# A change to a kernel

A Trainium2 kernel in Tile. Each change is traced through the code before it is run; then its result is given, and at the end why.

## The kernel

This version passes the check below.

~~~python
import math
from contextlib import ExitStack
import numpy as np
import concourse.bass as bass
import concourse.tile as tile
from concourse import mybir
F32 = mybir.dt.float32
FR = mybir.dt.float32r
BF = mybir.dt.bfloat16
HP = mybir.dt.float16
I32 = mybir.dt.int32
AF = mybir.ActivationFunctionType
ALU = mybir.AluOpType
AX = mybir.AxisListType
PSUM = bass.MemoryType.PSUM
DRAM = bass.MemoryType.DRAM
NB, S, D = 128, 64, 128
T = NB * S
CB = 8
CT = CB * S
NCH = NB // CB
ST = 2 * CT
NPAIR = 28
ROW = 132
DUMP = 8 * 128
QSC = 16.0
BIG = 60000.0
def constants():
    p = np.arange(128)
    q32 = p % 32
    eye = np.eye(128, dtype=np.float32)
    f, h = {}, {}
    f["ident"] = eye
    f["rsel"] = q32[:, None] == q32[None, :]
    f["rexp"] = (p[:, None] // 32) == np.arange(4)[None, :]
    f["negi"] = -eye
    f["rev"] = (8 - np.arange(8))[None, :] * np.ones((128, 1))
    f["iota"] = p[:, None]
    pr = [(a, b) for a in range(8) for b in range(a + 1, 8)]
    f["elo"] = np.array([a for a, b in pr])[None, :] * np.ones((128, 1))
    f["ehi"] = np.array([b for a, b in pr])[None, :] * np.ones((128, 1))
    f["inv"] = np.full((128, 128), 1.0 / 128.0)
    r = np.arange(128)
    f["osel"] = ((r % 16)[:, None] == np.arange(16)[None, :]) & (r[:, None] < 48)
    f["pc3"] = np.stack([(r >= 1), (r >= 2)], 1)
    f["pc"] = np.stack([(r >= 16), (r >= 32)], 1)
    same = (p[:, None] // 32) == (p[None, :] // 32)
    tri = q32[:, None] > q32[None, :]
    h["fdiag"] = np.where(same & tri, -BIG, 0.0)
    h["irep"] = np.where(q32[:, None] == (np.arange(512)[None, :] % 32), BIG, 0.0)
    kk = np.arange(CT)[None, :] % 64
    k32 = np.arange(32)
    h2 = {}
    h2["frep"] = np.tile(np.where(k32[:, None] > k32[None, :], -BIG, 0.0), (1, CT // 32))
    h2["krep"] = np.where(kk - 32 == k32[:, None], BIG, 0.0)
    h["lstr"] = p[:, None] < p[None, :]
    h["ones"] = np.ones((128, 128))
    off, packs = {}, {}
    for nm, d, dt in (("cf", f, np.float32), ("ch", h, np.float16), ("cm", h2, np.float16)):
        o = 0
        for k, v in d.items():
            off[k] = (nm, o, v.shape[1])
            o += v.shape[1]
        packs[nm] = np.ascontiguousarray(np.concatenate([v.astype(dt) for v in d.values()], 1))
    i = np.zeros((128, 64 + 8), np.int32)
    i[:, :64] = np.arange(64)[None, :] * 128 + p[:, None]
    i[:, 64:] = T + np.arange(8)[None, :] * 128 + p[:, None]
    packs["ci"] = i
    return packs, off
PACKS, OFF = constants()
CENT = np.eye(128, dtype=np.float32) - np.float32(1.0 / 128.0)
OPT = {}
class K:
    def __init__(s, ctx, tc, A, nch):
        s.ctx, s.tc, s.nc, s.A, s.nch = ctx, tc, tc.nc, A, nch
        e = ctx.enter_context
        s.cp = e(tc.tile_pool(name="cp", bufs=1))
        s.dr = e(tc.tile_pool(name="dr", bufs=2, space=DRAM))
        s.steps = {}
        s.st = {c: {} for c in range(nch)}
        s.sx = {e: {} for e in range(nch // 2)}
        s.mvs, s.kins = {}, {}
    def at(s, n, f):
        s.steps.setdefault(n, []).append(f)
    def const(s, n):
        if n == "cent":
            return s.w3[:, 2]
        nm, o, w = OFF[n]
        return s.packs[nm][:, o:o + w]
    def masks(s, i):
        fr, kr = OFF["frep"], OFF["krep"]
        q = s.nc.scalar.dma_start if i == 0 else (lambda a, b: s.sync(a, b, 0))
        q(s.Kx[i][96:128].rearrange("p a b t -> p (a b) t"),
                    s.A["cm"][:, kr[1]:kr[1] + kr[2]].unsqueeze(1).to_broadcast([32, 16, CT]))
        q(s.Qs[i][96:128], s.A["cm"][:, fr[1]:fr[1] + fr[2]].unsqueeze(1).to_broadcast([32, 4, CT]))
    def setup(s):
        nc, A, cp, tp = s.nc, s.A, s.cp, s.tp
        s.Qs, s.Kx, s.Vx, s.oh = [], [], [], []
        for i in range(2):
            s.Qs.append(s.kp.tile([128, 4, CT], HP, tag=f"Qs{i}", name=f"Qs{i}"))
            s.Kx.append(s.kp.tile([128, 4, 4, CT], HP, tag=f"Kx{i}", name=f"Kx{i}"))
            s.Vx.append(s.kp.tile([128, 2 * CB, 4, 36], F32, tag=f"Vx{i}", name=f"Vx{i}"))
            s.oh.append(s.kp.tile([48, 16, 32], BF, tag=f"oh{i}", name=f"oh{i}"))
        s.packs = {}
        s.w3 = cp.tile([128, 3, 128], F32, name="w3s")
        s.packs["cf"] = cp.tile([128, PACKS["cf"].shape[1]], F32, name="cf")
        s.packs["ch"] = cp.tile([128, PACKS["ch"].shape[1]], HP, name="ch")
        s.wts = cp.tile([128, 3, 128], F32, name="wts3")
        s.wv, s.wo, s.wop = s.wts[:, 0], s.wts[:, 1], s.wts[:, 2]
        mi = tp.tile([128, 256], I32, name="mi")
        g2 = tp.tile([128, 2], F32, name="g2")
        m3 = tp.tile([48, 8, 32], I32, name="m3")
        s.load_c(0, 1)
        nc.scalar.dma_start(s.w3, A["wqk"].rearrange("w p d -> p w d"))
        s.load_c(0, 2)
        s.load_x(0)
        s.masks(0)
        nc.sync.dma_start(s.wts, A["wvo"].rearrange("w p d -> p w d"))
        nc.sync.dma_start(s.packs["cf"], A["cf"])
        nc.sync.dma_start(s.packs["ch"], A["ch"])
        nc.sync.dma_start(mi, A["maskT"])
        nc.sync.dma_start(g2, A["g2"])
        nc.sync.dma_start(m3, A["mask3"])
        kv = s.Kx[0].rearrange("p a b t -> p (a b t)").bitcast(F32)
        nc.vector.memset(kv[0:96, 0:2560], 0.0)
        nc.gpsimd.memset(kv[0:96, 2560:4096], 0.0)
        s.vinit(0)
        s.wqc = cp.tile([128, 128], F32, name="wqc")
        s.proj(0, "k")
        s.qkout(0, "k")
        wps = s.po.tile([128, 512], F32, tag="po", name="wps")
        nc.tensor.matmul(wps[:, :128], s.w3[:, 2], s.w3[:, 0], start=True, stop=True)
        nc.vector.tensor_copy(s.wqc, wps[:, :128])
        s.proj(0, "q")
        s.qkout(0, "q")
        s.kin(0)
        s.qin(0)
        s.vproj(0)
        s.vout(0)
        s.vin(0)
        for R in range(4):
            s.stats1(0, R)
        s.rstd(-2)
        s.scale(0)
        s.negb = cp.tile([128, 128], FR, name="negb")
        nc.vector.tensor_copy(s.negb, s.const("negi"))
        s.nm = cp.tile([128, 256], F32, name="nm")
        nc.vector.tensor_scalar(s.nm, mi, 0.0, 1.0 / (math.sqrt(8.0) * QSC * QSC), ALU.is_equal, ALU.mult)
        s.scale2(0)
        s.tg = cp.tile([128, 2], F32, name="tg")
        nc.scalar.activation(s.tg, g2, AF.Tanh)
        s.ones3 = cp.tile([3, 128], BF, name="ones3")
        nc.vector.memset(s.ones3, 1.0)
        s.mf = cp.tile([48, 8, 32], F32, name="mf")
        nc.vector.tensor_scalar(s.mf, m3, 0.0, None, ALU.not_equal)
        s.meanfix(0)
    def vinit(s, i):
        s.nc.gpsimd.memset(s.Vx[i], 0.0)
        for g in range(4):
            s.nc.gpsimd.memset(s.Vx[i][g * 32:g * 32 + 32, :, g, 32:36], 1.0)
    def setup2(s):
        nc = s.nc
        s.masks(1)
        kv = s.Kx[1].rearrange("p a b t -> p (a b t)").bitcast(F32)
        with s.tc.issue_after(s.rx0):
            nc.gpsimd.memset(kv[0:96], 0.0)
            s.vinit(1)
    def load_c(s, c, part=3):
        st = s.st[c]
        for i, (n, a) in enumerate((("cT", "ctxT"), ("xT", "xT"))):
            if part >> i & 1:
                st[n] = s.io.tile([128, CT], F32, tag=n, name=f"{n}{c}")
                s.sync(st[n], s.A[a][:, c * CT:(c + 1) * CT], c - 3)
    def sync(s, dst, src, after=None):
        k = max([a for a in s.kins if after is not None and a <= max(after, 0)], default=None)
        with (ExitStack() if k is None else s.tc.issue_after(s.kins[k])):
            return s.nc.sync.dma_start(dst, src)
    def load_x(s, e):
        st = s.sx[e]
        st["x"] = s.io.tile([128, 8, 128], F32, tag="x", name=f"x{e}", bufs=3)
        s.sync(st["x"], s.A["x"][e * ST:(e + 1) * ST, :].rearrange("(t p) d -> p t d", p=128), 2 * e - 4)
    def proj(s, c, o):
        nc, st = s.nc, s.st[c]
        n, w = ("xT", s.wqc) if o == "q" else ("cT", s.w3[:, 1])
        oh = st[o + "h"] = s.wk.tile([128, CT], HP, tag=o + "h", name=f"{o}h{c}")
        ol = st[o + "l"] = s.wk.tile([128, CT], HP, tag=o + "l", name=f"{o}l{c}")
        p = s.pp.tile([128, 512], F32, tag="pm", name=f"p{o}{c}")
        nc.tensor.matmul(p, w, st[n], start=True, stop=True)
        f = s.wk.tile([128, 512], F32, tag="pf", name=f"f{o}{c}")
        nc.scalar.activation(f, p, AF.Copy, scale=QSC)
        nc.scalar.activation(oh, p, AF.Copy, scale=QSC)
        (nc.gpsimd if c else nc.vector).tensor_tensor(ol, f, oh, ALU.subtract)
    def vproj(s, c):
        nc, st = s.nc, s.st[c]
        st["v"] = s.wk.tile([128, 4, 128], F32, tag="v", name=f"v{c}")
        p = s.pp.tile([128, 4, 128], F32, tag="pm", name=f"pv{c}")
        for j in range(4):
            nc.tensor.matmul(p[:, j], st["cT"][:, j * 128:(j + 1) * 128], s.wv, start=True, stop=True, skip_group_check=True)
        nc.scalar.copy(st["v"], p)
    def qkout(s, c, o):
        st = s.st[c]
        d = st[o + "d"] = s.dr.tile([4, 3, 32, CT], HP, tag=o + "d", name=f"{o}d{c}")
        for part, n in enumerate("hhl" if o == "q" else "hlh"):
            s.nc.sync.dma_start(d[:, part], st[o + n])
    def vout(s, c):
        st = s.st[c]
        st["vd"] = s.dr.tile([4, 128, 128], F32, tag="vd", name=f"vd{c}")
        s.nc.sync.dma_start(st["vd"].rearrange("t p c -> p t c"), st["v"])
    def kin(s, c):
        kx = s.Kx[c % 2]
        for h in range(4):
            k = s.nc.sync.dma_start(kx[h * 24:h * 24 + 24, :, h, :], s.st[c]["kd"][h].rearrange("a (d g) t -> (a d) g t", g=4))
        s.kins[c] = k.ins
    def qin(s, c):
        s.nc.sync.dma_start(s.Qs[c % 2][0:96], s.st[c]["qd"].rearrange("h a (d g) t -> (h a d) g t", g=4))
    def vin(s, c):
        for g in range(4):
            s.nc.sync.dma_start(s.Vx[c % 2][g * 32:(g + 1) * 32, :, g, 0:32],
                                s.st[c]["vd"].rearrange("t (x k) (g c) -> k (t x) g c", k=32, g=4)[:, :, g, :])
    def mv(s, i):
        if i not in s.mvs:
            s.mvs[i] = s.sm.tile([128, 2, 8, 2], F32, tag="mv", name=f"mv{i}", bufs=3)
        return s.mvs[i]
    def stats1(s, e, R):
        if OPT.get("st1act", 0) and e:
            nc, st = s.nc, s.sx[e]
            if R == 0:
                st["m1"] = s.sm.tile([128, 2, 8], F32, tag="m1", name=f"m1{e}")
            m, sl = st["m1"], slice(R * 2, R * 2 + 2)
            jk = s.sm.tile([128, 128], F32, tag="jk", name=f"jk{e}{R}", bufs=1)
            for t in range(R * 2, R * 2 + 2):
                nc.scalar.activation(jk, st["x"][:, t], AF.Copy, accum_out=m[:, 0, t:t + 1])
            nc.gpsimd.tensor_scalar(m[:, 0, sl], m[:, 0, sl], -1.0 / 128, None, ALU.mult)
            for t in range(R * 2, R * 2 + 2):
                nc.scalar.activation(jk, st["x"][:, t], AF.Square, bias=m[:, 0, t:t + 1], accum_out=m[:, 1, t:t + 1])
            nc.gpsimd.tensor_scalar(s.mv(e - 2)[:, 0, sl, 1], m[:, 1, sl], 1.0 / 128, None, ALU.mult)
            return
        s.stats(s.sx[e]["x"], s.mv(e - 2)[:, 0], R, f"a{e}")
    def stats2(s, e, R):
        s.stats(s.sx[e]["x1"], s.mv(e)[:, 1], R, f"b{e}")
    def stats(s, src, mv, R, nm):
        for j in range(R * 2, R * 2 + 2):
            bn = s.sm.tile([128, 6], F32, tag="bn" + nm[0], name=f"bn{nm}{j}")
            s.nc.vector.bn_stats(bn, src[:, j, :])
            s.nc.vector.bn_aggr(mv[:, j, :], bn)
    def rstd(s, i):
        V = s.nc.vector
        sl = slice(0 if i + 2 < s.nch // 2 else 1, 2 if i >= 0 else 1)
        n = sl.stop - sl.start
        v = s.mv(i)[:, sl, :, 1]
        tl = lambda t, dt=F32: s.sm.tile([128, 2, 8], dt, tag="rs" + t, name=f"rs{t}{i}")[:, sl]
        h, gi, y, a = tl("h"), tl("g", I32), tl("y"), tl("a")
        V.tensor_scalar(h, v, 1e-5, 0.5, ALU.add, ALU.mult)
        V.tensor_scalar(gi, h.bitcast(I32), 1, None, ALU.arith_shift_right)
        V.tensor_scalar(y.bitcast(I32), gi, -1.0, float(0x5F3759DF - 0x400000 - 2**31), ALU.mult, ALU.add)
        for _ in range(3):
            V.tensor_tensor(a, y, y, ALU.mult)
            V.tensor_tensor(a, a, h, ALU.mult)
            V.scalar_tensor_tensor(y, a, 1.5, y, ALU.subtract, ALU.mult)
        if sl.start == 0:
            s.sx[i + 2]["r1"] = y[:, 0]
        if sl.stop == 2:
            s.sx[i]["r2"] = y[:, n - 1]
    def scale(s, e):
        nc, st = s.nc, s.sx[e]
        st["rx"] = s.sm.tile([128, 8, 4], F32, tag="rx", name=f"rx{e}")
        i = nc.gpsimd.tensor_tensor(st["rx"], st["r1"].unsqueeze(2).to_broadcast([128, 8, 4]),
                                s.const("rexp").unsqueeze(1).to_broadcast([128, 8, 4]), ALU.mult)
        if e == 0:
            s.rx0 = i.ins
    def scale2(s, e):
        nc, st = s.nc, s.sx[e]
        p = s.pp.tile([128, 512], F32, tag="pm", name=f"psc{e}")
        nc.tensor.matmul(p[:, :32], s.const("rsel"), st["rx"].rearrange("p a b -> p (a b)"), start=True, stop=True)
        st["sc"] = s.sm.tile([128, 32], F32, tag="sc", name=f"sc{e}")
        nc.vector.tensor_tensor(st["sc"], p[:, :32], s.nm[:, e * 32:(e + 1) * 32], ALU.mult)
    def meanfix(s, c):
        nc, st, sx = s.nc, s.st[c], s.sx[c // 2]
        cs = s.sm.tile([128, 16], F32, tag="cs", name=f"cs{c}")
        (nc.gpsimd if OPT.get("mfp", 0) else nc.vector).tensor_reduce(cs, st["cT"].rearrange("p (a k) -> p a k", k=32), AX.X, ALU.add)
        if c % 2 == 0:
            sx["cd"] = s.sm.tile([128, 16], F32, tag="cd", name=f"cd{c}")
        cv = cs.rearrange("p (b h) -> p b h", h=2)
        nc.gpsimd.tensor_tensor(sx["cd"][:, (c % 2) * 8:(c % 2) * 8 + 8], cv[:, :, 1], cv[:, :, 0], ALU.subtract)
    def meanfix2(s, e):
        nc, st = s.nc, s.sx[e]
        p = s.pp.tile([128, 512], F32, tag="pm", name=f"pmf{e}")
        nc.tensor.matmul(p[:, :16], s.wv, st["cd"], start=True, stop=True)
        st["vm"] = s.sm.tile([128, 3, 16], F32, tag="vm", name=f"vm{e}")
        nc.scalar.activation(st["vm"], p[:, :16].unsqueeze(1).to_broadcast([128, 3, 16]), AF.Copy, scale=1.0 / 64.0)
    def meanfix3(s, e):
        nc, st = s.nc, s.sx[e]
        p2 = s.pp.tile([128, 512], F32, tag="pm", name=f"pmg{e}")
        nc.tensor.matmul(p2[:48, :128], st["vm"].rearrange("p a b -> p (a b)"), s.wo, start=True, stop=True)
        tl = lambda t, dt: s.sm.tile([48, 128], dt, tag=t, name=f"{t}{e}", bufs=1)
        w, h1, t1, h2 = tl("w", F32), tl("h1", BF), tl("t1", F32), tl("h2", BF)
        nc.scalar.copy(w, p2[:48, :128])
        pc = s.const("pc")
        nc.gpsimd.tensor_copy(h1, w)
        nc.gpsimd.tensor_scalar(t1, h1, pc[:48, 0:1], None, ALU.mult)
        nc.gpsimd.tensor_tensor(t1, t1, w, ALU.subtract)
        nc.gpsimd.tensor_copy(h2, t1)
        st["w3"] = s.sm.tile([48, 128], BF, tag="w3", name=f"w3{e}")
        nc.gpsimd.tensor_scalar(w, h2, pc[:48, 1:2], None, ALU.mult)
        nc.gpsimd.tensor_tensor(st["w3"], w, t1, ALU.subtract)
    def onehot(s, e):
        s.nc.gpsimd.tensor_tensor(s.oh[e % 2],
                                  s.const("osel")[:48].unsqueeze(2).to_broadcast([48, 16, 32]),
                                  s.mf[:, e, :].unsqueeze(1).to_broadcast([48, 16, 32]), ALU.mult)
    def unit(s, n):
        return n // 6, (n // 3) % 2, n % 3
    def S_(s, n):
        nc = s.nc
        c, Q, u = s.unit(n)
        st = s.st[c]
        qs, kx = s.Qs[c % 2], s.Kx[c % 2]
        p = s.ps.tile([128, 512], F32, tag="S", name=f"S{n}")
        if u == 0:
            for b in range(4):
                t = (Q * 4 + b) * 64
                for g in range(4):
                    nc.tensor.matmul(p[g * 32:g * 32 + 32, b * 128:b * 128 + 128], qs[0:96, g, t:t + 32],
                                     kx[0:96, g, :, t:t + 32], start=(b == 0), stop=False, skip_group_check=True,
                                     tile_position=(0, g * 32))
            nc.tensor.matmul(p, s.const("fdiag"), s.const("irep"), start=False, stop=False, skip_group_check=True)
        else:
            for bb in range(2):
                t = (Q * 4 + (u - 1) * 2 + bb) * 64
                for g in range(4):
                    nc.tensor.matmul(p[g * 32:g * 32 + 32, bb * 256:bb * 256 + 256], qs[:, g, t + 32:t + 64],
                                     kx[:, g, :, t:t + 64], start=(bb == 0), stop=False, skip_group_check=True,
                                     tile_position=(0, g * 32))
        h = 16 if u == 0 else 8
        mx = s.sm.tile([128, 16], FR, tag="mx", name=f"mx{n}", bufs=4)
        nc.vector.tensor_reduce(mx[:, :h], p.rearrange("p (h k) -> p h k", h=h), AX.X, ALU.max)
        st["S", Q, u] = p, mx
    def X_(s, n):
        nc = s.nc
        c, Q, u = s.unit(n)
        st = s.st[c]
        p, mx = st["S", Q, u]
        h = 16 if u == 0 else 8
        nc.tensor.matmul(p, s.negb, mx[:, :h].unsqueeze(2).to_broadcast([128, h, 512 // h]), start=False, stop=True, skip_group_check=True)
        if u < 2:
            for n in ("E", "T"):
                st[n, Q, u] = s.wk.tile([128, 4, 4, 32 + 32 * u], F32, tag=f"{n}{u}", name=f"{n}{u}{c}_{Q}")
        E = st["E", Q, min(u, 1)]
        for b in (range(4) if u == 0 else range(2 * u - 2, 2 * u)):
            k = (((c % 2) * 2 + Q) * 2 + (u > 0)) * 4 + b
            sc = s.sx[c // 2]["sc"][:, k:k + 1]
            src = p[:, b * 128:(b + 1) * 128] if u == 0 else p[:, (b % 2) * 256:(b % 2 + 1) * 256]
            nc.scalar.activation(E[:, b], src.rearrange("p (h k) -> p h k", h=4), AF.Exp, scale=sc)
    def T_(s, c, Q, u):
        st = s.st[c]
        f = lambda n: st[n, Q, min(u, 1)].rearrange("p a b c -> p (a b c)")[:, max(u - 1, 0) * 512:max(u - 1, 0) * 512 + 512]
        s.nc.vector.transpose(f("T"), f("E"))
    def AV(s, c, Q, hf):
        nc, st = s.nc, s.st[c]
        vx, ET = s.Vx[c % 2], st["T", Q, hf]
        if hf == 0:
            st["a", Q] = s.pa.tile([128, 2, 4, 36], F32, tag="A", name=f"A{c}_{Q}")
        a = st["a", Q]
        for h in range(4):
            for kb in range(hf + 1):
                for b in range(4):
                    v = vx[:, (Q * 4 + b) * 2 + kb].rearrange("p g c -> p (g c)")[:, h::4]
                    nc.tensor.matmul(a[b * 32:b * 32 + 32, hf, h], ET[:, b, h, kb * 32:kb * 32 + 32], v,
                                     start=(hf == 0 and h == 0), stop=(hf == 1 and kb == 1 and h == 3),
                                     skip_group_check=True, tile_position=(0, b * 32))
    def N_(s, e, R):
        nc, sx = s.nc, s.sx[e]
        a = s.st[e * 2 + R // 2]["a", R % 2].rearrange("p t h (g c) -> p (t h g) c", c=9)
        r = s.sm.tile([128, 32], F32, tag="rc", name=f"rc{e}_{R}")
        nc.vector.reciprocal(r, a[:, :, 8])
        sx["An", R] = s.wk.tile([128, 2, 128], F32, tag="An", name=f"An{e}_{R}")
        nc.vector.tensor_tensor(sx["An", R].rearrange("p t (w c) -> p (t w) c", c=8), a[:, :, 0:8],
                                r.unsqueeze(2).to_broadcast([128, 32, 8]), ALU.mult)
    def Y_(s, e, R):
        nc, sx = s.nc, s.sx[e]
        p = sx["po", R] = s.po.tile([128, 4, 128], F32, tag="po", name=f"po{e}_{R}")
        for j in range(2):
            nc.tensor.transpose(p[:, j], sx["An", R][:, j], s.const("ident"))
        sx["AT", R] = s.wk.tile([128, 2, 128], F32, tag="AT", name=f"AT{e}_{R}")
        nc.scalar.copy(sx["AT", R], p[:, 0:2])
    def W_(s, e, R):
        nc, st = s.nc, s.sx[e]
        p = st["po", R]
        for j in range(2):
            nc.tensor.matmul(p[:, 2 + j], st["AT", R][:, j], s.wop, start=(j == 0), stop=(j == 1), skip_group_check=True)
        nc.tensor.matmul(p[:, 2], s.oh[e % 2][:, R * 4:R * 4 + 4].rearrange("p b q -> p (b q)"), st["w3"], start=False, stop=True, skip_group_check=True)
        if R == 0:
            st["x1"] = s.wk.tile([128, 8, 128], F32, tag="x1", name=f"x1{e}", bufs=2)
        sl = slice(R * 2, R * 2 + 2)
        nc.vector.scalar_tensor_tensor(st["x1"][:, sl], p[:, 2:4], s.tg[:, 0:1], st["x"][:, sl], ALU.mult, ALU.add)
    def norm2(s, e):
        nc, st = s.nc, s.sx[e]
        r = st["r2"]
        nb = s.sm.tile([128, 8], F32, tag="nb", name=f"nb{e}")
        nc.vector.scalar_tensor_tensor(nb, s.mv(e)[:, 1, :, 0], -1.0, r, ALU.mult, ALU.mult)
        nc.vector.tensor_scalar(nb, nb, 1.0, None, ALU.add)
        st["rw"] = s.wk.tile([128, 8, ROW], F32, tag="rw", name=f"rw{e}", bufs=3)
        for t in range(8):
            nc.scalar.activation(st["rw"][:, t, 0:128], st["x1"][:, t], AF.Identity, bias=nb[:, t:t + 1], scale=r[:, t:t + 1])
    def xpose(s, e, hf):
        nc, st = s.nc, s.sx[e]
        if hf == 0:
            st["xf"] = s.wk.tile([128, ST], F32, tag="xf", name=f"xf{e}")
        p = s.po.tile([128, 4, 128], F32, tag="po", name=f"pt{e}{hf}")
        for j in range(4):
            nc.tensor.transpose(p[:, j], st["rw"][:, hf * 4 + j, 0:128], s.const("ident"))
        nc.scalar.copy(st["xf"][:, hf * 512:hf * 512 + 512], p.rearrange("p a b -> p (a b)"))
    def logits(s, G, e):
        nc, st = s.nc, s.sx[e]
        i = G.index(e)
        p = s.po.tile([128, 512], F32, tag="po", name=f"pg{e}")
        for t in range(8):
            nc.tensor.matmul(p[:, t * 8:t * 8 + 8], st["xf"][:, t * 128:(t + 1) * 128], s.gw, start=True, stop=True, skip_group_check=True)
        if i == 0:
            s.sx[G[0]]["l"] = s.sm.tile([128, 64 * len(G)], F32, tag="gl", name=f"gl{e}", bufs=2)
        nc.scalar.copy(s.sx[G[0]]["l"][:, i * 64:i * 64 + 64], p[:, :64])
    def gate(s, G):
        e = G[0]
        nc, st = s.nc, s.sx[e]
        V = nc.vector
        nt = 8 * len(G)
        tl = lambda n, w=8 * nt, dt=F32: s.sm.tile([128, w], dt, tag="g" + n, name=f"g{n}{e}", bufs=1)
        v8 = lambda t: t.rearrange("p (t e) -> p t e", e=8)
        b8 = lambda t: t.unsqueeze(2).to_broadcast([128, nt, 8])
        l = st["l"]
        eq, oh1, l2, oh2, dx = tl("eq"), tl("o1"), tl("l2"), tl("o2"), tl("dx", 9 * nt)
        m1, k1, m2, k2 = tl("m1", nt), tl("k1", nt), tl("m2", nt), tl("k2", nt)
        rev = s.const("rev").unsqueeze(1).to_broadcast([128, nt, 8])
        V.tensor_reduce(m1, v8(l), AX.X, ALU.max)
        V.tensor_tensor(v8(eq), v8(l), b8(m1), ALU.is_equal)
        V.tensor_tensor(v8(eq), v8(eq), rev, ALU.mult)
        V.tensor_reduce(k1, v8(eq), AX.X, ALU.max)
        V.tensor_tensor(v8(oh1), v8(eq), b8(k1), ALU.is_equal)
        V.scalar_tensor_tensor(l2, oh1, -1e30, l, ALU.mult, ALU.add)
        V.tensor_reduce(m2, v8(l2), AX.X, ALU.max)
        V.tensor_tensor(v8(eq), v8(l2), b8(m2), ALU.is_equal)
        V.tensor_tensor(v8(eq), v8(eq), rev, ALU.mult)
        V.tensor_reduce(k2, v8(eq), AX.X, ALU.max)
        V.tensor_tensor(v8(oh2), v8(eq), b8(k2), ALU.is_equal)
        V.tensor_tensor(oh1, oh1, oh2, ALU.add)
        V.tensor_tensor(v8(dx[:, :8 * nt]), v8(l), b8(m1), ALU.subtract)
        V.tensor_tensor(dx[:, 8 * nt:], m2, m1, ALU.subtract)
        nc.scalar.activation(dx, dx, AF.Exp)
        z, w2, sw = tl("z", nt), tl("w2", nt), tl("sw", nt)
        V.tensor_reduce(z, v8(dx[:, :8 * nt]), AX.X, ALU.add)
        V.reciprocal(z, z)
        V.tensor_scalar(z, z, s.tg[:, 1:2], None, ALU.mult)
        V.tensor_tensor(w2, z, dx[:, 8 * nt:], ALU.mult)
        V.tensor_tensor(sw, k1, k2, ALU.is_lt)
        V.tensor_tensor(m1, w2, z, ALU.subtract)
        V.tensor_tensor(sw, sw, m1, ALU.mult)
        for i, q in enumerate(G):
            rw, f = s.sx[q]["rw"], slice(i * 8, i * 8 + 8)
            V.tensor_tensor(rw[:, :, 128], z[:, f], sw[:, f], ALU.add)
            V.tensor_tensor(rw[:, :, 129], w2[:, f], sw[:, f], ALU.subtract)
            nc.gpsimd.tensor_copy(rw[:, :, 130].bitcast(I32), s.packs["ci"][:, q * 8:q * 8 + 8])
            nc.gpsimd.memset(rw[:, :, 131], 0.0)
        ph = s.sm.tile([128, nt, NPAIR], HP, tag="ph", name=f"ph{e}")
        m = v8(oh1)
        o = 0
        for a in range(7):
            n = 7 - a
            nc.gpsimd.tensor_tensor(ph[:, :, o:o + n], m[:, :, a + 1:8], m[:, :, a:a + 1].to_broadcast([128, nt, n]), ALU.mult)
            o += n
        st["ph"] = ph
    def route(s, G):
        e, nt = G[0], 8 * len(G)
        nc, st = s.nc, s.sx[e]
        V = nc.vector
        R = s.rt
        ph = st["ph"]
        p = s.po.tile([128, nt + 1, NPAIR], F32, tag="po", name=f"pp{e}")
        one = s.const("ones")
        nc.tensor.matmul(p[:, 1:], one, ph[:, 0:1].to_broadcast([128, nt, NPAIR]), start=True, stop=False, skip_group_check=True)
        for t in range(1, nt):
            nc.tensor.matmul(p[:, t + 1:], one, ph[:, t:t + 1].to_broadcast([128, nt - t, NPAIR]), start=False, stop=False, skip_group_check=True)
        nc.tensor.matmul(p[:, 0:nt], s.const("lstr"), ph, start=False, stop=True, skip_group_check=True)
        pr = s.sm.tile([128, nt + 1, NPAIR], F32, tag="rp", name=f"rp{e}", bufs=1)
        nc.scalar.copy(pr, p)
        p = pr
        tl = lambda n, w=NPAIR, dt=F32: s.sm.tile([128, w], dt, tag="r" + n, name=f"r{n}{e}", bufs=1)
        cn, ov, ni, n = tl("cn"), tl("ov"), tl("ni", dt=I32), tl("n")
        cmc, dab, bc, np_, en = tl("cmc"), tl("dab"), tl("bc"), tl("np"), tl("en")
        V.tensor_tensor(cmc, R["cap"], R["c"], ALU.subtract)
        V.tensor_tensor(cn, R["c"], p[:, nt], ALU.add)
        V.tensor_tensor(ov, p[:, nt], cmc, ALU.subtract)
        V.tensor_scalar(ni, ov, 127.0, 0.0, ALU.add, ALU.max)
        V.tensor_scalar(ni, ni, 7, None, ALU.arith_shift_right)
        V.tensor_copy(n, ni)
        sa, sb = R["sa"], R["sb"]
        V.tensor_copy(sa[:, 16:], n)
        for k in (1, 2, 4, 8, 16):
            V.tensor_tensor(sb[:, 16:], sa[:, 16:], sa[:, 16 - k:16 - k + NPAIR], ALU.add)
            sa, sb = sb, sa
        V.scalar_tensor_tensor(np_, sa[:, 16:], R["na"], n, ALU.add, ALU.subtract)
        bb = tl("bb")
        V.scalar_tensor_tensor(bb, np_, 128.0, R["cap"], ALU.mult, ALU.subtract)
        V.tensor_tensor(dab, R["A"], bb, ALU.subtract)
        V.tensor_tensor(bc, bb, R["c"], ALU.add)
        b8 = lambda t: t.unsqueeze(1).to_broadcast([128, nt, NPAIR])
        ad = s.sm.tile([128, nt, NPAIR], F32, tag="rad", name=f"rad{e}", bufs=1)
        lt = s.sm.tile([128, nt, NPAIR], F32, tag="rlt", name=f"rlt{e}", bufs=1)
        V.tensor_tensor(lt, p[:, 0:nt], b8(cmc), ALU.is_lt)
        V.tensor_tensor(ad, p[:, 0:nt], b8(bc), ALU.add)
        nc.gpsimd.tensor_tensor(lt, lt, b8(dab), ALU.mult)
        nc.gpsimd.tensor_tensor(ad, ad, lt, ALU.add)
        nc.gpsimd.tensor_tensor(ad, ad, ph, ALU.mult)
        sl = tl("sl", nt)
        V.tensor_reduce(sl, ad, AX.X, ALU.add)
        st["slot"] = s.sm.tile([128, nt], I32, tag="slot", name=f"slot{e}")
        V.tensor_copy(st["slot"], sl)
        V.scalar_tensor_tensor(en, n, 0.0, dab, ALU.is_gt, ALU.mult)
        V.tensor_tensor(R["A"], R["A"], en, ALU.subtract)
        V.tensor_tensor(en, np_, n, ALU.add)
        ge = tl("ge")
        V.tensor_scalar(ge, np_, s.const("iota"), None, ALU.is_le)
        V.scalar_tensor_tensor(ge, en, s.const("iota"), ge, ALU.is_gt, ALU.mult)
        V.tensor_tensor(R["own"], R["own"], ge, ALU.add)
        V.tensor_copy(R["c"], cn)
        V.scalar_tensor_tensor(R["cap"], n, 128.0, R["cap"], ALU.mult, ALU.add)
        V.tensor_tensor(R["na"], R["na"], sa[:, 16 + NPAIR - 1:16 + NPAIR], ALU.add)
    def scatter(s, G, e):
        nc, st = s.nc, s.sx[e]
        o = G.index(e) * 8
        slot = s.sx[G[0]]["slot"]
        for t in range(8):
            i = nc.gpsimd.indirect_dma_start(out=s.xb[:, :], out_offset=bass.IndirectOffsetOnAxis(ap=slot[:, o + t:o + t + 1], axis=0),
                                             in_=st["rw"][:, t], in_offset=None)
            s.tc.declare_no_dep(i.ins, group="rows", reason="every token has a slot of its own")
            s.tc.add_to_no_dep_group("rows", i.ins)
    def setup3(s):
        nc, A, cp = s.nc, s.A, s.cp
        s.packs["ci"] = cp.tile([128, 72], I32, name="ci")
        s.sync(s.packs["ci"], A["ci"], 0)
        gw = s.tp.tile([128, 8], F32, name="gwr")
        gb = s.tp.tile([1, 8], F32, name="gbr")
        s.sync(gw, A["gwT"], 0)
        s.sync(gb, A["gate_b"].rearrange("(o n) -> o n", o=1), 0)
        p = s.pp.tile([128, 512], F32, tag="pm", name="pgw")
        nc.tensor.matmul(p[:, :8], s.const("cent"), gw, start=True, stop=False)
        nc.tensor.matmul(p[:, :8], s.const("inv")[0:1], gb, start=False, stop=True)
        s.gw = cp.tile([128, 8], F32, name="gw")
        nc.scalar.copy(s.gw, p[:, :8])
        s.rt = {k: cp.tile([128, w], F32, tag="rt" + k, name="rt" + k)
                for k, w in (("c", NPAIR), ("cap", NPAIR), ("A", NPAIR), ("own", NPAIR), ("na", 1), ("sa", 16 + NPAIR), ("sb", 16 + NPAIR))}
        for t in s.rt.values():
            nc.gpsimd.memset(t, 0.0)
        pad = s.wk.tile([128, 8, ROW], F32, tag="rw", name="pad", bufs=3)
        nc.gpsimd.memset(pad, 0.0)
        nc.gpsimd.tensor_copy(pad[:, :, 130].bitcast(I32), s.packs["ci"][:, 64:72])
        s.NP = (s.nch * CT + NPAIR * 127) // 128
        s.xb = s.dr.tile([s.NP * 128, ROW], F32, name="xb", bufs=1)
        s.pad = pad
    def prefill(s, i):
        if i < s.NP:
            n = min(8, s.NP - i)
            s.sync(s.xb[i * 128:(i + n) * 128].rearrange("(j p) w -> p j w", p=128), s.pad[:, :n], 1 + i // 40)
        else:
            s.sync(s.A["out"][T:T + DUMP].rearrange("(j p) w -> p j w", p=128), s.pad[:, :, 0:128], 2)
    def shared_w(s):
        nc, A, cp = s.nc, s.A, s.cp
        wr = s.wk.tile([128, 512], F32, tag="pf", name="swr")
        br = s.wk.tile([1, 512], F32, tag="sbr", name="sbr", bufs=1)
        b2 = s.sm.tile([48, 128], F32, tag="w", name="sb2f", bufs=1)[0:3]
        s.sw2 = cp.tile([128, 2, 128], F32, name="sw2")
        s.sync(wr, A["ws13T"], 1)
        s.sync(br, A["bs13"], 1)
        s.sync(s.sw2, A["ws2T"].rearrange("(f p) d -> p f d", p=128), 1)
        s.sync(b2, A["bs2"].rearrange("(o n) -> o n", o=1).to_broadcast([3, 128]), 1)
        p = s.pp.tile([128, 512], F32, tag="pm", name="psw")
        nc.tensor.matmul(p, s.const("cent"), wr, start=True, stop=False)
        nc.tensor.matmul(p, s.const("inv")[0:1], br, start=False, stop=True)
        s.swh = cp.tile([128, 512], FR, name="swh")
        s.swl = cp.tile([128, 512], FR, name="swl")
        for m in range(2):
            w = slice(m * 256, m * 256 + 256)
            nc.scalar.activation(s.swh[:, w], p[:, w], AF.Copy, scale=1.0 - 0.5 * m)
            nc.vector.scalar_tensor_tensor(s.swl[:, w], p[:, w], 1.0 - 0.5 * m, s.swh[:, w].bitcast(F32), ALU.mult, ALU.subtract)
        s.sb3 = cp.tile([3, 128], BF, name="sb3")
        h1, t1, h2 = [s.sm.tile([48, 128], d, tag=t, name=f"sb{t}", bufs=1)[0:3] for t, d in (("h1", BF), ("t1", F32), ("h2", BF))]
        pc = s.const("pc3")[0:3]
        nc.vector.tensor_copy(h1, b2)
        nc.vector.scalar_tensor_tensor(t1, h1, pc[:, 0:1], b2, ALU.mult, ALU.subtract)
        nc.vector.tensor_copy(h2, t1)
        nc.vector.scalar_tensor_tensor(s.sb3, h2, pc[:, 1:2], t1, ALU.mult, ALU.subtract)
    def shs(s, e, hf):
        nc, st = s.nc, s.sx[e]
        xs = st["xf"][:, hf * 512:hf * 512 + 512]
        h = st["sh", hf] = s.wk.tile([128, 512], FR, tag="sh", name=f"sh{e}{hf}")
        l = st["sl", hf] = s.wk.tile([128, 512], FR, tag="sl", name=f"sl{e}{hf}")
        nc.scalar.copy(h, xs)
        nc.gpsimd.tensor_tensor(l, xs, h.bitcast(F32), ALU.subtract)
    def sha(s, e, hf, f):
        nc, st = s.nc, s.sx[e]
        h, l = st["sh", hf], st["sl", hf]
        pp = []
        for m in range(2):
            w = slice(m * 256 + f * 128, m * 256 + f * 128 + 128)
            p = s.po.tile([128, 512], F32, tag="po", name=f"sa{e}{hf}{f}{m}")
            nc.tensor.matmul(p, s.swh[:, w], h, start=True, stop=False)
            nc.tensor.matmul(p, s.swh[:, w], l, start=False, stop=False)
            nc.tensor.matmul(p, s.swl[:, w], h, start=False, stop=True)
            pp.append(p)
        a = s.wk.tile([128, 512], F32, tag="sg", name=f"sg{e}{hf}{f}")
        nc.scalar.activation(a, pp[0], AF.Tanh, scale=0.5)
        g = st["hh", hf, f] = s.wk.tile([128, 512], F32, tag=f"hh{f}", name=f"shh{e}{hf}{f}", bufs=1)
        nc.vector.scalar_tensor_tensor(a, a, 1.0, pp[0], ALU.add, ALU.mult)
        nc.scalar.copy(g, pp[1])
        nc.gpsimd.tensor_tensor(g, a, g, ALU.mult)
    def shz(s, e, hf):
        nc, st = s.nc, s.sx[e]
        z = s.po.tile([128, 4, 128], F32, tag="po", name=f"sz{e}{hf}")
        for t in range(4):
            for f in range(2):
                nc.tensor.matmul(z[:, t], st["hh", hf, f][:, t * 128:(t + 1) * 128], s.sw2[:, f], start=(t == 0 and f == 0), stop=False, skip_group_check=True)
        nc.tensor.matmul(z, s.ones3, s.sb3.unsqueeze(1).to_broadcast([3, 4, 128]), start=False, stop=True, skip_group_check=True)
        sl = slice(hf * 4, hf * 4 + 4)
        x1 = st["x1"][:, sl]
        nc.vector.scalar_tensor_tensor(x1, z, s.tg[:, 1:2], x1, ALU.mult, ALU.add)
        c = e * 2 + hf
        nc.sync.dma_start(s.A["out"][c * CT:(c + 1) * CT].rearrange("(t p) d -> p t d", p=128), x1)
    def routed_all(s):
        nc, A, tc = s.nc, s.A, s.tc
        E = mybir.EngineType
        with ExitStack() as x:
            cp = x.enter_context(tc.tile_pool(name="rcp", bufs=1, reuse_waits="tile"))
            wk = x.enter_context(tc.tile_pool(name="rwk", bufs=3, reuse_waits="tile"))
            px = x.enter_context(tc.tile_pool(name="rpx", bufs=2, space=PSUM, reuse_waits="tile"))
            ident = s.const("ident")
            wr = cp.tile([128, 2048], F32, name="rwr")
            br = cp.tile([1, 2048], F32, name="rbr")
            wh = cp.tile([128, 2048], FR, name="rwh")
            wl = cp.tile([128, 2048], FR, name="rwl")
            w2 = cp.tile([128, 1024], F32, name="rw2")
            b2 = cp.tile([128, 1024], F32, name="rb2")
            nc.sync.dma_start(wr, A["w13T"])
            nc.sync.dma_start(br, A["b13"])
            nc.sync.dma_start(w2.rearrange("p (e d) -> p e d", e=8), A["w2T"].rearrange("e p d -> p e d"))
            nc.sync.dma_start(b2, A["b2"].rearrange("(o e) d -> o (e d)", o=1).to_broadcast([128, 1024]))
            for j in range(4):
                w = slice(j * 512, j * 512 + 512)
                p = px.tile([128, 512], F32, tag="a", name=f"prw{j}")
                nc.tensor.matmul(p, s.const("cent"), wr[:, w], start=True, stop=False)
                nc.tensor.matmul(p, s.const("inv")[0:1], br[:, w], start=False, stop=True)
                nc.scalar.copy(wh[:, w], p)
                nc.vector.tensor_tensor(wl[:, w], p, wh[:, w].bitcast(F32), ALU.subtract)
            ep = cp.tile([128, 2], F32, name="rep")
            tmp = cp.tile([128, NPAIR], F32, name="rtmp")
            for j, n in enumerate(("elo", "ehi")):
                nc.vector.tensor_tensor(tmp, s.rt["own"], s.const(n), ALU.mult)
                nc.vector.tensor_reduce(ep[:, j:j + 1], tmp, AX.X, ALU.add)
            p = px.tile([128, 512], F32, tag="x", name="pep", bufs=1)
            for j in range(2):
                nc.tensor.transpose(p[0:1, j * 128:(j + 1) * 128], ep[:, j:j + 1], ident)
            et = cp.tile([1, 128, 2], I32, name="ret")
            nc.vector.tensor_copy(et.rearrange("p i j -> p j i"), p[0:1, :256].rearrange("p (j i) -> p j i", j=2))
            adds = []
            for g in range(0, s.NP, 4):
                n = min(4, s.NP - g)
                pg = wk.tile([128, 4, ROW], F32, tag="pg", name=f"pg{g}")
                nc.sync.dma_start(pg[:, :n], s.xb[g * 128:(g + n) * 128].rearrange("(j p) w -> p j w", p=128))
                _, ee = nc.values_load_multi_w_load_instructions(
                    et[0:1, g:g + n].rearrange("p i j -> p (i j)"), engines=(E.PE, E.DVE), min_val=0, max_val=7,
                    skip_runtime_bounds_check_because="an expert's number, one of eight by construction")
                p = px.tile([128, 4, 128], F32, tag="x", name=f"px{g}", bufs=1)
                for i in range(n):
                    nc.tensor.transpose(p[:, i], pg[:, i, 0:128], ident)
                xh = wk.tile([128, 4, 128], FR, tag="xh", name=f"xh{g}")
                xl = wk.tile([128, 4, 128], FR, tag="xl", name=f"xl{g}")
                nc.scalar.copy(xh[:, :n], p[:, :n])
                nc.vector.tensor_tensor(xl[:, :n], p[:, :n], xh[:, :n].bitcast(F32), ALU.subtract)
                for i in range(n):
                    r, q = pg[:, i], g + i
                    a = px.tile([128, 2, 2, 128], F32, tag="a", name=f"pa{q}")
                    for j in range(2):
                        w = bass.ds(ee[i * 2 + j] * 256, 256)
                        for k, (u, v) in enumerate(((xh, wh), (xl, wh), (xh, wl))):
                            nc.tensor.matmul(a[:, j], u[:, i], v[:, w], start=(k == 0 and j == 0), stop=(k == 2), skip_group_check=True)
                    sg = wk.tile([128, 2, 128], F32, tag="sg", name=f"sg{q}")
                    nc.scalar.activation(sg, a[:, :, 0], AF.Silu)
                    h = wk.tile([128, 2, 128], F32, tag="h", name=f"h{q}")
                    for j in range(2):
                        nc.vector.scalar_tensor_tensor(h[:, j], a[:, j, 1], r[:, 128 + j:129 + j], sg[:, j], ALU.mult, ALU.mult)
                    ht = px.tile([128, 2, 128], F32, tag="ht", name=f"pht{q}")
                    for j in range(2):
                        nc.tensor.transpose(ht[:, j], h[:, j], ident)
                    hs = wk.tile([128, 2, 128], F32, tag="hs", name=f"hs{q}")
                    nc.scalar.copy(hs, ht)
                    y = px.tile([128, 128], F32, tag="y", name=f"py{q}")
                    for j in range(2):
                        nc.tensor.matmul(y, hs[:, j], w2[:, bass.ds(ee[i * 2 + j] * 128, 128)], start=(j == 0), stop=(j == 1))
                    o1 = wk.tile([128, 128], F32, tag="o1", name=f"o1{q}")
                    o2 = wk.tile([128, 128], F32, tag="o2", name=f"o2{q}", bufs=8)
                    nc.vector.scalar_tensor_tensor(o1, b2[:, bass.ds(ee[i * 2] * 128, 128)], r[:, 128:129], y, ALU.mult, ALU.add)
                    nc.vector.scalar_tensor_tensor(o2, b2[:, bass.ds(ee[i * 2 + 1] * 128, 128)], r[:, 129:130], o1, ALU.mult, ALU.add)
                    ins = nc.gpsimd.indirect_dma_start(out=A["out"][:, :], out_offset=bass.IndirectOffsetOnAxis(ap=r[:, 130:131].bitcast(I32), axis=0),
                                                       in_=o2, in_offset=None, compute_op=ALU.add)
                    for z in adds[-7:]:
                        tc.declare_no_dep(ins.ins, z, reason="rows of different tokens")
                    adds.append(ins.ins)
    def plan(s):
        L = lambda f, *a: (lambda: f(*a))
        N = s.nch * 6
        NE = s.nch // 2
        at = s.at
        P = dict(T=2, AV=3, N=3, Y=4, W=5, st=5, rs=6, n2=6, xp=8, lg=9, ga=10, ro=13, sc=15, sh=9, shd=6, f1=3, z=5,
                 S2=-8, S3=4, pf=6, sw=8, x1=-2, lx=22, s1=18, scl=6, oh=2, mf=1,
                 lc=18, pk=12, pq=11, ko=11, qo=10, vp=9, vo=8, mn=8, ki=7, qi=7, vi=4)
        P.update({k: v for k, v in OPT.items() if k in P})
        for n in range(N):
            c, Q, u = s.unit(n)
            at(n, L(s.S_, n))
            at(n + 1, L(s.X_, n))
            at(n + P["T"], L(s.T_, c, Q, u))
            if u != 1:
                at(n + P["AV"], L(s.AV, c, Q, u // 2))
            if u == 2:
                e, R = c // 2, (c % 2) * 2 + Q
                at(n + P["N"], L(s.N_, e, R))
                at(n + P["Y"], L(s.Y_, e, R))
                at(n + P["W"], L(s.W_, e, R))
                at(n + P["st"], L(s.stats2, e, R))
        for e in range(NE):
            b = e * 12 + 11
            at(b + P["rs"], L(s.rstd, e))
            at(b + P["n2"], L(s.norm2, e))
            at(b + P["xp"], L(s.xpose, e, 0))
            at(b + P["xp"], L(s.xpose, e, 1))
            G = [e & ~1, e | 1] if (e | 1) < NE - 2 else [e]
            at(b + P["lg"], L(s.logits, G, e))
            if e == G[-1]:
                at(b + P["ga"], L(s.gate, G))
                at(b + P["ro"], L(s.route, G))
                for q in G:
                    at(b + P["sc"], L(s.scatter, G, q))
            for hf in range(2):
                v = b + P["sh"] + P["shd"] * hf
                at(v, L(s.shs, e, hf))
                at(v + 1, L(s.sha, e, hf, 0))
                at(v + P["f1"], L(s.sha, e, hf, 1))
                at(v + P["z"], L(s.shz, e, hf))
            v = e * 12
            if e:
                at(max(v - P["lx"], P["x1"]), L(s.load_x, e))
                for R in range(4):
                    at(max(v - P["s1"] + R, P["x1"] + 2 + R), L(s.stats1, e, R))
                at(v - P["scl"], L(s.scale, e))
                at(v - P["scl"] + 2, L(s.scale2, e))
                at(v - P["oh"], L(s.onehot, e))
            at(v + P["mf"], L(s.meanfix2, e))
            at(v + P["mf"] + 1, L(s.meanfix3, e))
        if NE > 1:
            at(P["x1"] + 6, L(s.rstd, -1))
        for c in range(1, s.nch):
            v = c * 6
            at(v - P["lc"], L(s.load_c, c))
            at(v - P["pk"], L(s.proj, c, "k"))
            at(v - P["pq"], L(s.proj, c, "q"))
            at(v - P["ko"], L(s.qkout, c, "k"))
            at(v - P["qo"], L(s.qkout, c, "q"))
            at(v - P["vp"], L(s.vproj, c))
            at(v - P["vo"], L(s.vout, c))
            at(v - P["mn"], L(s.meanfix, c))
            at(v - P["ki"], L(s.kin, c))
            at(v - P["qi"], L(s.qin, c))
            at(v - P["vi"], L(s.vin, c))
        at(P["S2"], L(s.setup2))
        at(P["S3"], L(s.setup3))
        NP = (s.nch * CT + NPAIR * 127) // 128
        for k, i in enumerate([*range(0, NP, 8), NP]):
            at(P["pf"] + k, L(s.prefill, i))
        at(P["sw"], L(s.shared_w))
    def run(s):
        with ExitStack() as x:
            e = x.enter_context
            s.ps = e(s.tc.tile_pool(name="ps", bufs=OPT.get("ps", 3), space=PSUM))
            s.pa = e(s.tc.tile_pool(name="pa", bufs=1, space=PSUM))
            s.pp = e(s.tc.tile_pool(name="pp", bufs=1, space=PSUM))
            s.po = e(s.tc.tile_pool(name="po", bufs=OPT.get("po", 3), space=PSUM))
            s.kp = e(s.tc.tile_pool(name="kp", bufs=1))
            s.io = e(s.tc.tile_pool(name="io", bufs=2))
            s.wk = e(s.tc.tile_pool(name="wk", bufs=2))
            s.sm = e(s.tc.tile_pool(name="sm", bufs=2))
            with s.tc.tile_pool(name="tp", bufs=1) as s.tp:
                s.setup()
                s.onehot(0)
                s.plan()
                for n in sorted(s.steps):
                    for f in s.steps[n]:
                        f()
        s.routed_all()
def body(nc, tc, nch=NCH, **A):
    with ExitStack() as ctx:
        K(ctx, tc, A, nch).run()
def layout(i):
    g = {n[7:] if n.startswith("L0_ffn_") else n: np.asarray(v) for n, v in i.items()}
    WQ, WK, WV, WO = [g["L0_xattn_" + n] for n in ("WQ", "WK", "WV", "WO")]
    x, c, m = g["x"].reshape(T, D), g["ctx_1024"].reshape(T, D), g["mask_BxS2_ik0"]
    a = dict(x=x.reshape(32, 4, 2, 32, D).transpose(0, 2, 1, 3, 4).reshape(T, D), xT=x.T, ctxT=c.T, mask=m, maskT=np.tile(m.reshape(8, 4, 4, 2, 32).transpose(4, 0, 1, 3, 2).reshape(32, 256), (4, 1)), mask3=np.tile(m.reshape(8, 16, 64)[:, :, :32].transpose(1, 0, 2), (3, 1, 1)),
             g2=np.tile(np.concatenate([g["g_xattn"], g["g_ffn"]])[None, :], (128, 1)))
    a["wqk"] = np.stack([w.reshape(128, 4, 4, 8).transpose(0, 2, 3, 1).reshape(128, 128) for w in (WQ, WK)] + [CENT])
    o4 = WO.reshape(4, 4, 8, 128)
    a["wvo"] = np.stack([WV.reshape(128, 4, 4, 8).transpose(0, 1, 3, 2).reshape(128, 128),
                         o4.transpose(0, 2, 1, 3).reshape(128, 128), o4.transpose(1, 0, 2, 3).reshape(128, 128)])
    a["gwT"], a["gate_b"] = g["gate_w"].T, g["gate_b"]
    a["ws13T"] = np.concatenate([g["ws1"].T, g["ws3"].T], 1)
    a["bs13"] = np.concatenate([g["bs1"], g["bs3"]])[None, :]
    a["ws2T"], a["bs2"] = g["ws2"].T, g["bs2"]
    a["w13T"] = np.stack([g["w1"], g["w3"]], 1).reshape(2048, 128).T
    a["b13"] = np.stack([g["b1"], g["b3"]], 1).reshape(1, 2048)
    a["w2T"], a["b2"] = g["w2"].transpose(0, 2, 1), g["b2"]
    a = {n: np.ascontiguousarray(v) for n, v in a.items()}
    a.update(PACKS)
    return a
def unlay(o):
    return o[:T].reshape(32, 2, 4, 32, D).transpose(0, 2, 1, 3, 4).reshape(NB, S, D)
def kernel(**inputs):
    import concourse.bacc as bacc
    from concourse.bass_utils import run_bass_kernel_spmd
    nc = bacc.Bacc("TRN2", target_bir_lowering=False, num_devices=1)
    arrays, aps = {}, {}
    for n, v in layout(inputs).items():
        arrays[f"in_{n}_dram"] = v
        aps[n] = nc.dram_tensor(f"in_{n}_dram", v.shape, mybir.dt.from_np(v.dtype), kind="ExternalInput").ap()
    aps["out"] = nc.dram_tensor("out_0_dram", (T + DUMP, D), F32, kind="ExternalOutput").ap()
    with tile.TileContext(nc, schedule_with_timeline_sim=True) as tc:
        body(nc, tc, **aps)
    r = run_bass_kernel_spmd(nc, [arrays], core_ids=[0])
    return unlay(r.results[0]["out_0_dram"])
~~~

## The check

Each version is built for the chip and then run in the instruction-level simulator with its race detector on. The run must end, and the outputs must be finite and agree with the reference within bounds. A version can fail by a data race, a semaphore race, a deadlock, NaN or inf, wrong values, a read of memory that it has not written, or a refusal by the build. The simulator fills memory that was never written with NaN and refuses most reads of bytes that still belong to an earlier tile. Tile gives a tile its slot at its first write; tiles of one tag take their slots in the order in which the code first writes them, while other ready work may be reordered; a deadlock over slots is found when the kernel is built.

## Change 1, to the kernel above

~~~diff
--- before.py
+++ after.py
@@ -587,9 +587,19 @@
         nc.vector.scalar_tensor_tensor(t1, h1, pc[:, 0:1], b2, ALU.mult, ALU.subtract)
         nc.vector.tensor_copy(h2, t1)
         nc.vector.scalar_tensor_tensor(s.sb3, h2, pc[:, 1:2], t1, ALU.mult, ALU.subtract)
+    def park(s, e):
+        st = s.sx[e]
+        for n in ("xf", "x1"):
+            st[n + "d"] = s.dr.tile([128, ST], F32, name=f"{n}d{e}", bufs=1)
+            s.nc.sync.dma_start(st[n + "d"], st[n] if n == "xf" else st[n].rearrange("p a b -> p (a b)"))
+    def unpark(s, e, hf):
+        st, w = s.sx[e], slice(hf * 512, hf * 512 + 512)
+        for n, t in (("xf", "xT"), ("x1", "cT")):
+            st[n, hf] = s.io.tile([128, CT], F32, tag=t, name=f"{n}l{e}{hf}")
+            s.nc.sync.dma_start(st[n, hf], st[n + "d"][:, w])
     def shs(s, e, hf):
         nc, st = s.nc, s.sx[e]
-        xs = st["xf"][:, hf * 512:hf * 512 + 512]
+        xs = st["xf", hf] if ("xf", hf) in st else st["xf"][:, hf * 512:hf * 512 + 512]
         h = st["sh", hf] = s.wk.tile([128, 512], FR, tag="sh", name=f"sh{e}{hf}")
         l = st["sl", hf] = s.wk.tile([128, 512], FR, tag="sl", name=f"sl{e}{hf}")
         nc.scalar.copy(h, xs)
@@ -619,7 +629,7 @@
                 nc.tensor.matmul(z[:, t], st["hh", hf, f][:, t * 128:(t + 1) * 128], s.sw2[:, f], start=(t == 0 and f == 0), stop=False, skip_group_check=True)
         nc.tensor.matmul(z, s.ones3, s.sb3.unsqueeze(1).to_broadcast([3, 4, 128]), start=False, stop=True, skip_group_check=True)
         sl = slice(hf * 4, hf * 4 + 4)
-        x1 = st["x1"][:, sl]
+        x1 = st["x1", hf].rearrange("p (a b) -> p a b", b=128) if ("x1", hf) in st else st["x1"][:, sl]
         nc.vector.scalar_tensor_tensor(x1, z, s.tg[:, 1:2], x1, ALU.mult, ALU.add)
         c = e * 2 + hf
         nc.sync.dma_start(s.A["out"][c * CT:(c + 1) * CT].rearrange("(t p) d -> p t d", p=128), x1)
@@ -707,7 +717,7 @@
         N = s.nch * 6
         NE = s.nch // 2
         at = s.at
-        P = dict(T=2, AV=3, N=3, Y=4, W=5, st=5, rs=6, n2=6, xp=8, lg=9, ga=10, ro=13, sc=15, sh=9, shd=6, f1=3, z=5,
+        P = dict(T=2, AV=3, N=3, Y=4, W=5, st=5, rs=6, n2=6, xp=8, lg=9, ga=10, ro=13, sc=15, sh=9, shd=6, df=2, dd=6, dl=4, trs=0, tn2=0, txp=0, tlg=2, tga=4, tro=8, tsc=12, f1=3, z=5,
                  S2=-8, S3=4, pf=6, sw=8, x1=-2, lx=22, s1=18, scl=6, oh=2, mf=1,
                  lc=18, pk=12, pq=11, ko=11, qo=10, vp=9, vo=8, mn=8, ki=7, qi=7, vi=4)
         P.update({k: v for k, v in OPT.items() if k in P})
@@ -726,19 +736,27 @@
                 at(n + P["st"], L(s.stats2, e, R))
         for e in range(NE):
             b = e * 12 + 11
-            at(b + P["rs"], L(s.rstd, e))
-            at(b + P["n2"], L(s.norm2, e))
-            at(b + P["xp"], L(s.xpose, e, 0))
-            at(b + P["xp"], L(s.xpose, e, 1))
+            lag = (lambda k: P[k]) if e < NE - 1 else (lambda k: P[k] + P["t" + k])
+            at(b + lag("rs"), L(s.rstd, e))
+            at(b + lag("n2"), L(s.norm2, e))
+            at(b + lag("xp"), L(s.xpose, e, 0))
+            at(b + lag("xp"), L(s.xpose, e, 1))
             G = [e & ~1, e | 1] if (e | 1) < NE - 2 else [e]
-            at(b + P["lg"], L(s.logits, G, e))
+            at(b + lag("lg"), L(s.logits, G, e))
             if e == G[-1]:
-                at(b + P["ga"], L(s.gate, G))
-                at(b + P["ro"], L(s.route, G))
+                at(b + lag("ga"), L(s.gate, G))
+                at(b + lag("ro"), L(s.route, G))
                 for q in G:
-                    at(b + P["sc"], L(s.scatter, G, q))
+                    at(b + lag("sc"), L(s.scatter, G, q))
+            lo = NE - 1 - OPT.get("ndef", 3)
             for hf in range(2):
                 v = b + P["sh"] + P["shd"] * hf
+                if e >= lo:
+                    v = NE * 12 - 1 + P["df"] + ((e - lo) * 2 + hf) * P["dd"]
+                    if e < NE - 1:
+                        if hf == 0:
+                            at(b + P["xp"], L(s.park, e))
+                        at(v - P["dl"], L(s.unpark, e, hf))
                 at(v, L(s.shs, e, hf))
                 at(v + 1, L(s.sha, e, hf, 0))
                 at(v + P["f1"], L(s.sha, e, hf, 1))
~~~

### Trace

1. The diff, in order.
- New `park(e)`: two DRAM tiles from `s.dr`, `xfd{e}` and `x1d{e}`, [128,1024] F32, `bufs=1`, no tag; two sync DMAs out of SBUF tags `xf` and `x1`.
- New `unpark(e, hf)`: tiles [128,512] F32 in the `io` tags `xT` and `cT`, filled by sync DMAs from column window `w`.
- `shs`: source becomes `st["xf", hf]` where that key exists.
- `shz`: `x1` becomes the unparked tile viewed as [128,4,128] where the key exists.
- `P`: new keys df, dd, dl, trs, tn2, txp, tlg, tga, tro, tsc.
- `plan`: later steps for the last block's tail, and later steps for the shared expert of blocks e >= lo, with park and unpark.

2. Schedule numbers. nch = 16, so NE = 8 and N = 96. `lo = NE - 1 - 3` = 4. For e >= 4, `v = 95 + 2 + ((e-4)*2+hf)*6`: e4 at 97, 103; e5 at 109, 115; e6 at 121, 127; e7 at 133, 139. Park is at `b + 8`: 67, 79, 91 for e = 4, 5, 6. Unpark is at v-4: 93, 99, 105, 111, 117, 123. e7 is not parked, since `if e < NE - 1` excludes it. `sorted(s.steps)` takes steps up to 144 without a bound.

3. Does `lag` find every key? It builds "t" + rs, n2, xp, lg, ga, ro, sc. All seven are in `P`. Neither lambda's body names `e`, so late binding of `e` does no harm.

4. Is the parked data complete? `xpose(e,0)` and `xpose(e,1)` are appended at the same step before `park(e)`, so both halves of `xf` are written earlier in program order. `x1{e}` gets its last write in `W_(e,3)`, at n+5 with n = 12e+11, that is 12e+16. For e = 4 that is 64, against park at 67. The in-place add of `shz` no longer touches this tile for parked blocks, and `norm2` (12e+17) and `stats2` only read it. The copy is therefore the pre-FFN x1, as the shared path needs.

5. Layout. `x1` viewed as "p (a b)" puts t at columns t*128. Half hf takes columns hf*512 to hf*512+511, i.e. t = hf*4..hf*4+3, matching the old `sl`. The `xf` half is the same slice as before. `shz` views [128,512] as "p (a b) -> p a b" with b=128, giving [128,4,128], the shape of `z` and of the out DMA. The pairings ("xf" in tag xT, "x1" in tag cT) only name storage; each loads from `st[n + "d"]` under its own n.

6. Is the DRAM round trip ordered? Two DMAs on one queue are not ordered by issue; the Trainium skill's DMA page requires the completion semaphore. Here source and target are pool tiles of `s.dr`, so the write by `st[n + "d"]` and the read `st[n + "d"][:, w]` are a tracked RAW pair and a wait is generated. `kd`, `qd` and `vd` take the same route.

7. Could the untagged DRAM tiles share one tag? With a tag guessed from the subscript expression, six tiles would share it. Existing lines `s.packs["cf"] = cp.tile(..., name="cf")` and `s.packs["ch"] = cp.tile(..., name="ch")` are untagged, in a bufs=1 pool, and `cf` lives to the end; `cf` is written before `ch`. They need distinct slots, so an explicit name separates them. The new names `xfd4`, `x1d4`, ... are all distinct. How a default tag is formed is not printed in full, so a little doubt remains here.

8. Slots of `io` (bufs 2 for the tags `xT` and `cT`). The last `load_c(15)` is at 90-18 = 72; its cT is last read by `meanfix(15)` at 82, and xT by `proj(15,"q")` at 79. First unpark is at 93. Numbering unparks k = 0..5: unpark k at 93+6k, `shs` read of the xT tile at 97+6k, `shz` and its out DMA on the cT tile at 102+6k. Unpark k+2 is at 105+6k, after 102+6k. Two slots suffice in program order: k=0 frees before k=2 (102 < 105); middle k=2: 114 < 117; k=3: 120 < 123. No slot wait points forward. Tile size is 2048 B per partition, as for the tag already.

9. Slots of `xf` (bufs 2) and `x1` (bufs 2). xf6 at 91 needs xf4, last read by park at 67 and `logits` at 68. xf7 at 103 needs xf5, read at 79 and 80. xf7 then lives to 139 with no successor. x1_6 is first written at 79 and x1_4 is last read at 67. x1_7 is first written at 91, x1_5 last read at 79. Without parking, deferral would have held these; the park closes that.

10. `hh0`/`hh1` have bufs=1. `shz` k reads at v+5, and the next `sha(...,0)` writes at v+7. Between e3 and e4: e3 hf1 has v = 62, z at 67; the next write is at 98. `sh` and `sl` are last read at v+3, with two slots. All release first.

11. The `po` PSUM tag, bufs 3. A tile spans `Y_` to `W_`: 96 to 97 and 99 to 100 for the last two. Between 96 and 97 `route([6])` takes one tile; W_ precedes the shared-expert work in step 97 by append order. Between 99 and 100 no other po tile is taken, since unit functions are appended first. `sha` needs two tiles, freed by its own activation and DVE reads. At most three are held together. No bank arrangement changes.

12. Last block's tail. rstd 101, norm2 101, xpose 103, logits 95+9+2 = 106, gate 109, route 116, scatter 122. Each producer stays before its consumer. `route([6])` at 96 precedes `route([7])`, so the running `R["c"]` order holds. rw7 is written at 101 after scatter(6) at 98, and no rw tile follows it. `gate([7])` at 109 reuses bufs=1 tags after 93 and 96.

13. Final accumulation. The last `shz` out write is now at 144, still before `routed_all` in program order. The indirect adds on `A["out"]` drop dependences only on `adds[-7:]`, never on the plain out writes. The first add therefore waits for them, and later ones follow on the same Pool queue. `xb` reads still follow every scatter.

14. Space and operands. No SBUF or PSUM tag grows. DRAM grows by six 512 KiB tiles. The new transfers are plain F32 on the sync queue with contiguous rows, which is legal. `shs` and `shz` keep their engines; z is the only PSUM tensor input of the DVE add. The routed pools reuse the closed `io` space under `reuse_waits="tile"`, with the late accesses tracked as tile accesses.

15. Weighing. No fault was found. The riskiest new access is `unpark`'s read of the parked DRAM tile, closed by the tile dependence between `dma_start(st[n + "d"], ...)` and `dma_start(st[n, hf], st[n + "d"][:, w])`. Slot rotation in `io` closes by 102 < 105. The forecast is a pass, with small doubt over default tags and the late tail's scheduling.

Verdict before the run: it passes the check (chance of passing: 88 in 100).

### Result

The version passed the check.

## Why change 1 passed

A near version deadlocked:

~~~text
DeadlockException: Deadlock detected!
Tile xh5_6966 (needed by I-6968, InstDMACopy from kernel.py::600) is waiting for a slot of tag 'x1' of pool 'wk' (bufs=2); all of that tag's slots are held by x17_6448, xh6_6893.
Tile xg5_6965 (needed by I-6967, InstDMACopy from kernel.py::600) is waiting for a slot of tag 'xf' of pool 'wk' (bufs=2); all of that tag's slots are held by xf7_6952, xg6_6892.
If the tiles on a line above must be live at the same time, raise bufs= for their tag or give some of them another tag.
  line 847, in kernel: with tile.TileContext(nc, schedule_with_timeline_sim=True) as tc:
~~~

From that version to this one (the hunks that bear on the fault; one other is left out):

~~~diff
--- before.py
+++ after.py
@@ -593,13 +593,12 @@
             st[n + "d"] = s.dr.tile([128, ST], F32, name=f"{n}d{e}", bufs=1)
             s.nc.sync.dma_start(st[n + "d"], st[n] if n == "xf" else st[n].rearrange("p a b -> p (a b)"))
-    def unpark(s, e):
-        st = s.sx[e]
-        st["xf"] = s.wk.tile([128, ST], F32, tag="xf", name=f"xg{e}")
-        st["x1"] = s.wk.tile([128, 8, 128], F32, tag="x1", name=f"xh{e}", bufs=2)
-        for n in ("xf", "x1"):
-            s.nc.sync.dma_start(st[n] if n == "xf" else st[n].rearrange("p a b -> p (a b)"), st[n + "d"])
+    def unpark(s, e, hf):
+        st, w = s.sx[e], slice(hf * 512, hf * 512 + 512)
+        for n, t in (("xf", "xT"), ("x1", "cT")):
+            st[n, hf] = s.io.tile([128, CT], F32, tag=t, name=f"{n}l{e}{hf}")
+            s.nc.sync.dma_start(st[n, hf], st[n + "d"][:, w])
     def shs(s, e, hf):
         nc, st = s.nc, s.sx[e]
-        xs = st["xf"][:, hf * 512:hf * 512 + 512]
+        xs = st["xf", hf] if ("xf", hf) in st else st["xf"][:, hf * 512:hf * 512 + 512]
         h = st["sh", hf] = s.wk.tile([128, 512], FR, tag="sh", name=f"sh{e}{hf}")
         l = st["sl", hf] = s.wk.tile([128, 512], FR, tag="sl", name=f"sl{e}{hf}")
@@ -719,5 +718,5 @@
         NE = s.nch // 2
         at = s.at
-        P = dict(T=2, AV=3, N=3, Y=4, W=5, st=5, rs=6, n2=6, xp=8, lg=9, ga=10, ro=13, sc=15, sh=9, shd=6, df=2, dd=5, dl=3, f1=3, z=5,
+        P = dict(T=2, AV=3, N=3, Y=4, W=5, st=5, rs=6, n2=6, xp=8, lg=9, ga=10, ro=13, sc=15, sh=9, shd=6, df=2, dd=6, dl=4, trs=0, tn2=0, txp=0, tlg=2, tga=4, tro=8, tsc=12, f1=3, z=5,
                  S2=-8, S3=4, pf=6, sw=8, x1=-2, lx=22, s1=18, scl=6, oh=2, mf=1,
                  lc=18, pk=12, pq=11, ko=11, qo=10, vp=9, vo=8, mn=8, ki=7, qi=7, vi=4)
@@ -738,23 +737,25 @@
         for e in range(NE):
             b = e * 12 + 11
-            at(b + P["rs"], L(s.rstd, e))
-            at(b + P["n2"], L(s.norm2, e))
-            at(b + P["xp"], L(s.xpose, e, 0))
-            at(b + P["xp"], L(s.xpose, e, 1))
+            lag = (lambda k: P[k]) if e < NE - 1 else (lambda k: P[k] + P["t" + k])
+            at(b + lag("rs"), L(s.rstd, e))
+            at(b + lag("n2"), L(s.norm2, e))
+            at(b + lag("xp"), L(s.xpose, e, 0))
+            at(b + lag("xp"), L(s.xpose, e, 1))
             G = [e & ~1, e | 1] if (e | 1) < NE - 2 else [e]
-            at(b + P["lg"], L(s.logits, G, e))
+            at(b + lag("lg"), L(s.logits, G, e))
             if e == G[-1]:
-                at(b + P["ga"], L(s.gate, G))
-                at(b + P["ro"], L(s.route, G))
+                at(b + lag("ga"), L(s.gate, G))
+                at(b + lag("ro"), L(s.route, G))
                 for q in G:
-                    at(b + P["sc"], L(s.scatter, G, q))
-            late = NE - 1 - e if e < NE - 1 and e >= NE - 1 - OPT.get("ndef", 3) else 0
-            w = b + P["sh"]
-            if late:
-                at(b + P["xp"], L(s.park, e))
-                w = NE * 12 - 1 + P["df"] + late * P["dd"]
-                at(w - P["dl"], L(s.unpark, e))
+                    at(b + lag("sc"), L(s.scatter, G, q))
+            lo = NE - 1 - OPT.get("ndef", 3)
             for hf in range(2):
-                v = w + P["shd"] * hf
+                v = b + P["sh"] + P["shd"] * hf
+                if e >= lo:
+                    v = NE * 12 - 1 + P["df"] + ((e - lo) * 2 + hf) * P["dd"]
+                    if e < NE - 1:
+                        if hf == 0:
+                            at(b + P["xp"], L(s.park, e))
+                        at(v - P["dl"], L(s.unpark, e, hf))
                 at(v, L(s.shs, e, hf))
                 at(v + 1, L(s.sha, e, hf, 0))
~~~

The risk was slot rotation for reloaded data. In the near version `late * P["dd"]` put block 6 at w = 102, block 5 at 107, block 4 at 112, while block 7 stayed at 104. `unpark(5)` at 104 wanted whole tiles in tags `xf` and `x1`. Both slots of each were held, as the message says, by `xf7`/`xg6` and `x17`/`xh6`.

The message does not print the closing edge. The likely one is tag `sh`: `shs(5,0)` at 107 is written in the code before `shs(6,1)` at 108 and `shs(7,1)` at 110. The `sh` tile of block 5 needs `xg5`, and `xg5` needs `xg6` or `xf7` released. Those releases need `shs` calls whose `sh` tiles come later in the same tag.

The passing version reloads one half into `s.io.tile([128, CT], F32, tag=t, ...)`, whose tags were last read at 79 (`xT`) and 82 (`cT`). It also queues all late halves in one series, `((e - lo) * 2 + hf) * P["dd"]`. Use k ends with its `shz` at 102+6k, and the reload needing its slot comes at 105+6k, so no slot wait points to a later use. The deciding rule, that tiles of one tag are first written in code order, comes from the check's description.

On a chip. No chip run of this version is shown, and a pass in the simulator leaves that open.

The trace in hindsight. The forecast was right. Step 8 decided it, with steps 9 and 10 closing `xf`, `x1`, `hh0`/`hh1` and `sh`/`sl`. Step 7 left a guess about the default tags of the DRAM tiles; the pass shows no failure from it, and the names `xfd4`, `x1d4` differ. The pass also settles step 15's doubt over the late tail's scheduling, in the simulator only.

To carry over. When deferred work reloads tiles into shared tags, lay out each tag's first writes and last reads by step number, and check that no tile waits for a slot whose release needs a tile later in the order of another tag.
